# A change to a kernel

A Trainium2 kernel in raw Bass. Each change is traced through the code before it is run; then its result is given, and at the end why.

## The inputs

From the reference program:

~~~python
kernel_name = 'mk_conv_attn_hybrid_d4_conv_nchw512_r4_86b449'
~~~

The reference program's inputs, by name, type and shape:

~~~text
x: float32 [16, 128, 32, 32]
L0_conv_conv_w: float32 [128, 8, 3, 3]
L0_conv_bn1_gamma: float32 [128]
L0_conv_bn1_beta: float32 [128]
L0_conv_bn2_gamma: float32 [128]
L0_conv_bn2_beta: float32 [128]
L0_conv_prelu_a: float32 [128]
L1_conv_w_qkv: float32 [384, 128]
L1_conv_w_dw: float32 [384, 1, 5, 5]
L1_conv_w_pw: float32 [48, 8, 8]
L1_conv_w_proj: float32 [128, 256]
L1_conv_bn_gamma: float32 [128]
L1_conv_bn_beta: float32 [128]
L2_attn_wq_s: float32 [128, 128]
L2_attn_wk_s: float32 [128, 128]
L2_attn_wv_r: float32 [128, 32]
L2_attn_wq_r: float32 [128, 128]
L2_attn_wk_ret: float32 [16, 16]
L2_attn_w_out: float32 [128, 128]
L2_ffn_router_w: float32 [11, 128]
L2_ffn_W1: float32 [6, 128, 341]
L2_ffn_b1: float32 [6, 341]
L2_ffn_W2: float32 [6, 341, 128]
L2_ffn_b2: float32 [6, 128]
L3_attn_Wq: float32 [128, 4096]
L3_attn_bq: float32 [4096]
L3_attn_Wk: float32 [128, 1024]
L3_attn_bk: float32 [1024]
L3_attn_Wv: float32 [128, 1024]
L3_attn_bv: float32 [1024]
L3_attn_Wo: float32 [1024, 128]
L3_attn_bo: float32 [128]
L3_ffn_gate_w: float32 [1, 128, 8]
L3_ffn_experts: float32 [8, 128, 128]
~~~

## The kernel

This version passes the check below. Parts that the changes do not touch are left out, as marked.

~~~python
from contextlib import ExitStack
import concourse.bass as bass
from concourse import mybir
F32 = mybir.dt.float32
BF16 = mybir.dt.bfloat16
ALU = mybir.AluOpType
ACT = mybir.ActivationFunctionType
AX = mybir.AxisListType
C = 128
B = 16
HW = 32
N = HW * HW
T = B * N
CH = 512
NCH = T // CH
EPS = 1e-5
class Chain:
    def __init__(self, eng, sem, base=0):
        self.eng, self.sem, self.base, self.n = eng, sem, base, 0
    def __call__(self, ins):
        self.n += 1
        ins.then_inc(self.sem, 1)
        self.eng.wait_ge(self.sem, self.base + self.n)
class Mem:
# ... lines 25 to 33 left out
    def sb(self, name, shape, dt=F32):
        return self.ctx.enter_context(self.nc.sbuf_tensor(f"{self.tag}_{name}", shape, dt))
    def ps(self, name, shape, dt=F32):
        return self.ctx.enter_context(self.nc.psum_tensor(f"{self.tag}_{name}", shape, dt))
    def sem(self, name):
        self.sems.append(self.nc.alloc_semaphore(f"{self.tag}_{name}"))
        return self.sems[-1]
# ... lines 41 to 54 left out
        s = m.sem("step")
# ... lines 56 to 73 left out
def phase_conv(nc, K, D, X):
    P = HW + 2
    TAPS = 9
    CIN = 8
    NW = CIN * TAPS
    with Mem(nc, "conv") as m:
        Y = m.sb("Y", [C, T])
# ... lines 81 to 101 left out
        rg_ready, s1_ready, s2_ready, sw_ready = (m.sem(x) for x in ("rg_ready", "s1_ready", "s2_ready", "sw_ready"))
# ... lines 103 to 117 left out
            def _(sp):
                for q in range(4):
                    sp.dma_start(X[:, q * 4 * N:(q + 1) * 4 * N].rearrange("c (b n) -> c b n", n=N),
                                 D["x"][4 * q:4 * q + 4].rearrange("b c n -> c b n")).then_inc(x_in[q], 16)
                with sp.Fori(0, B) as b:
                    sp.wait_ge(acc_saved, 2 * b + 4)
                    sp.dma_start(D["conv"][:, bass.ds(b * N, N)], Y[:, bass.ds(b * N, N)]).then_inc(y_out, 16)
                sp.wait_ge(y_out, 16 * B)
# ... lines 126 to 295 left out
        for t, (py, px) in enumerate(PATTERN):
# ... lines 297 to 305 left out
def wait_if(eng, sem, value):
    if not isinstance(value, int) or value > 0:
        eng.wait_ge(sem, value)
# ... lines 309 to 322 left out
TAPS = 25
# ... lines 324 to 330 left out
def phase_linatt(nc, K, D, X):
    with Mem(nc, "la") as m:
# ... lines 333 to 368 left out
        w_in = m.sem("w_in")
# ... lines 370 to 406 left out
        with nc.Block() as block:
            @block.sync
            def _(sp):
                def residual(b):
                    for h in range(2):
                        wait_if(sp, x_final, 2 * b + h - 1)
                        sp.dma_start(res[h][:, :], D["conv"][:, bass.ds(b * N + h * CH, CH)]).then_inc(res_in[h], 16)
# ... lines 414 to 598 left out
            def _(v):
# ... lines 600 to 602 left out
                def sums(b):
                    for h in range(2):
                        v.wait_ge(linear, 2 * b + h + 1)
                        v.scalar_tensor_tensor(res[h][:, :], half(b, h), resid[:, bass.ds(b, 1)], res[h][:, :], ALU.mult, ALU.add)\
                         .then_inc(summed, 1)
                    for h in range(2):
                        v.wait_ge(summed, 4 * b + h + 1)
                        v.tensor_tensor(half(b, h), half(b, h), res[h][:, :], ALU.add).then_inc(summed, 1)
# ... lines 611 to 620 left out
                v.wait_ge(w_in, 80)
# ... lines 622 to 697 left out
            def _(a):
                def lines(b):
                    a.wait_ge(shift_ready, b + 1)
                    for h in range(2):
                        a.wait_ge(res_in[h], 16 * b + 16)
                        a.activation(res[h][:, :], res[h][:, :], ACT.Identity, bias=shift[:, :],
                                     scale=resid[:, 2 * B + 1:2 * B + 2]).then_inc(linear, 1)
                def negatives(b):
                    for h in range(2):
                        a.wait_ge(summed, 4 * b + h + 3)
                        a.activation(res[h][:, :], res[h][:, :], ACT.Relu, scale=-1.0).then_inc(negative, 1)
# ... lines 709 to 712 left out
                def project(b, u):
                    n = acc_project(b)
                    for c in range(6):
# ... lines 716 to 723 left out
                        a.copy(interior(u, p, 16 * h, 16), acc[(c + 2) % 4][:, :].rearrange("c (y x) -> c y x", x=HW)).then_inc(acc_saved, 1)
                def chunk(b, c, last):
# ... lines 726 to 730 left out
                    else:
                        if h == 0:
                            wait_if(a, tp_ready, tp_aggregate(b - 1, False) + 2 * part + 2 if not isinstance(b, int) or b else 0)
                        a.copy(agg[:, part, cols], acc[c][:, :]).then_inc(acc_saved, 1)
                def work(step, b, last):
                    if step[0] == "tp":
# ... lines 737 to 744 left out
                        else:
                            a.copy(vT[:, lo:hi, 0:C], tp[c % 2][:, 0:hi - lo, :]).then_inc(tp_saved, 1)
                    elif step[0] == "nr":
                        h = step[1]
                        a.wait_ge(rb_ready, 2 * b + h + 1)
                        for z in range(2):
                            wait_if(a, o_ready, 4 * b + 2 * h + z - 1)
                            a.copy(recs[z][:, :], rb[z][:, :]).then_inc(recs_ready, 1)
                    elif step[0] == "y":
# ... lines 754 to 757 left out
                        a.copy(y[h][:, :], yp[:, :]).then_inc(y_saved, 1)
# ... lines 759 to 778 left out
def phase_linatt_norm(nc, K, D, X):
    with Mem(nc, "lan") as m:
# ... lines 781 to 784 left out
        S, T0, V = (cv[:, i:i + 1] for i in range(3))
# ... lines 786 to 789 left out
        W = 2 * N
        NT = T // W
        with nc.Block() as block:
            @block.sync
            def _(sp):
                def load(k, u):
                    sp.dma_start(y[u][:, :], D["proj"][:, bass.ds(k * W, W)]).then_inc(y_in[u], 16)
                load(0, 0)
                load(1, 1)
                with sp.Fori(1, NT // 2) as i:
                    for u in range(2):
                        sp.wait_ge(sum_ready, 2 * i + u - 1)
                        load(2 * i + u, u)
            @block.gpsimd
            def _(g):
                for i, name in enumerate(("bn_gamma", "bn_beta")):
                    g.dma_start(par[:, i:i + 1], col(D["L1_conv_" + name])).then_inc(par_in, 16)
                g.wait_ge(var_ready, 1)
                step = Chain(g, pool)
                rsqrt_eps(g, step, K, S, mv[:, 1:2], EPS)
                g.sem_inc(s_ready, 1)
# ... lines 811 to 827 left out
            def _(a):
                a.wait_ge(coef_ready, 1)
                with a.Fori(0, NT // 2) as i:
                    for u in range(2):
                        a.wait_ge(y_in[u], 16 * i + 16)
                        a.activation(y[u][:, :], y[u][:, :], ACT.Identity, bias=T0, scale=S).then_inc(lin_ready, 1)
def over(eng, total, step, r=2, peel=1):
    for n in range(r * peel):
        step(n, n % r, False)
    with eng.Fori(peel, total // r - 1) as i:
        for u in range(r):
            step(r * i + u, u, False)
    for n in range(total - r, total):
        step(n, n % r, n == total - 1)
def ahead(n, r=2):
    return not isinstance(n, int) or n + r < NCH
class LayerNorm:
    def __init__(self, m, K, X, r=2):
        self.K, self.X, self.r = K, X, r
        self.xs = [m.sb(f"ln_xs{u}", [C, CH]) for u in range(r)]
        self.xt = [m.sb(f"ln_xt{u}", [C, 4, C]) for u in range(r)]
        self.st = [m.sb(f"ln_st{u}", [C, 4, 6]) for u in range(r)]
        self.mv = [m.sb(f"ln_mv{u}", [C, 4, 2]) for u in range(r)]
        self.ab = [m.sb(f"ln_ab{u}", [C, 2, 4]) for u in range(r)]
        self.front = [m.ps(f"ln_front{u}", [C, 4, C]) for u in range(r)]
        self.back = m.ps("ln_back", [C, CH])
        self.staged = [m.sem(f"ln_staged{u}") for u in range(r)]
        self.front_ready, self.stat, self.mv_ready, self.gp, self.ab_ready, self.xt_ready, self.back_ready, self.saved = (
            m.sem("ln_" + x) for x in ("front_ready", "stat", "mv_ready", "gp", "ab_ready", "xt_ready", "back_ready", "saved"))
    def sync(self, sp, n, u):
        wait_if(sp, self.front_ready, n - self.r + 1)
        sp.dma_start(self.xs[u][:, :], self.X[:, bass.ds(n * CH, CH)]).then_inc(self.staged[u], 16)
    def tensor_front(self, pe, n, u):
        pe.wait_ge(self.staged[u], (16 // self.r) * (n - u) + 16)
        wait_if(pe, self.xt_ready, n - self.r + 1)
        for r in range(4):
            last = pe.transpose(self.front[u][:, r, :], self.xs[u][:, r * C:(r + 1) * C], self.K["ident"][:, :])
        last.then_inc(self.front_ready, 1)
    def tensor_back(self, pe, n, u):
        pe.wait_ge(self.xt_ready, n + 1)
        wait_if(pe, self.saved, n)
        for r in range(4):
            last = pe.transpose(self.back[:, r * C:(r + 1) * C], self.xt[u][:, r, :], self.K["ident"][:, :])
# ... lines 871 to 882 stand in the diff
    def gpsimd(self, g, n, u):
        g.wait_ge(self.mv_ready, n + 1)
        wait_if(g, self.xt_ready, n - self.r + 1)
        rstd, shift = self.ab[u][:, 0, :], self.ab[u][:, 1, :]
        g.tensor_tensor(rstd, self.mv[u][:, :, 1], self.K["eps"][:, :], ALU.add).then_inc(self.gp, 1)
        g.wait_ge(self.gp, 3 * n + 1)
        g.tensor_tensor(rstd, rstd, self.K["neghalf"][:, 0:4], ALU.pow).then_inc(self.gp, 1)
        g.wait_ge(self.gp, 3 * n + 2)
        g.tensor_tensor(shift, self.mv[u][:, :, 0], rstd, ALU.mult).then_inc(self.gp, 1)
        g.wait_ge(self.gp, 3 * n + 3)
        g.tensor_tensor(shift, shift, self.K["negone"][:, :], ALU.mult).then_inc(self.ab_ready, 1)
    def scalar(self, a, n, u, used=None):
        a.wait_ge(self.ab_ready, n + 1)
        wait_if(a, self.back_ready, n - self.r + 1)
        if used is not None:
            used(n, u)
        for r in range(4):
            last = a.activation(self.xt[u][:, r, :], self.front[u][:, r, :], ACT.Identity,
                                bias=self.ab[u][:, 1, r:r + 1], scale=self.ab[u][:, 0, r:r + 1])
        last.then_inc(self.xt_ready, 1)
    def vector_save(self, v, n, out):
        v.wait_ge(self.back_ready, n + 1)
        v.tensor_copy(out, self.back[:, :]).then_inc(self.saved, 1)
SH = 8
DH = 16
RH = 2
# ... lines 909 to 914 left out
def phase_attn_prep(nc, K, D, X):
    R = 4
    with Mem(nc, "ap") as m:
        ln = LayerNorm(m, K, X)
# ... lines 919 to 929 left out
        w_in, pool, m_ready, w_ready, wu_mm = (m.sem(x) for x in ("w_in", "pool", "m_ready", "w_ready", "wu_mm"))
# ... lines 931 to 935 left out
        with nc.Block() as block:
            @block.sync
            def _(sp):
                for dst, src in ((wq, "wq_s"), (wk, "wk_s"), (wqr, "wq_rT"), (wkr, "wk_retT")):
                    sp.dma_start(dst[:, :], D[src]).then_inc(w_in, 16)
                sp.dma_start(wuv[:, C:C + RVW], D["wv_r"]).then_inc(w_in, 16)
# ... lines 942 to 948 left out
                for w in range(R):
                    sp.wait_ge(z_out[w], 16 * NCH // R)
                    sp.wait_ge(u_out[w], 16 * NCH // R)
# ... lines 952 to 962 left out
                def step(n, w, last):
                    ln.gpsimd(g, n, w % 2)
                    if not isinstance(n, int) or n > 1:
                        lows(n - 2, (w - 2) % R)
# ... lines 967 to 970 left out
            def _(pe):
# ... lines 972 to 974 left out
                pe.wait_ge(w_in, 80)
                def step(n, u, last):
# ... lines 977 to 979 left out
                    pe.wait_ge(ln.saved, n + 1)
# ... lines 981 to 993 left out
            def _(v):
                step = Chain(v, vec)
                v.wait_ge(w_in, 80)
# ... lines 997 to 1001 left out
                def step(n, w, last):
                    u = w % 2
                    wait_if(v, uv_ready, 2 * n - 2)
                    ln.vector_save(v, n, xc[u][:, :])
                    if not isinstance(n, int) or n > 0:
                        results(n - 1, (w - 1) % R)
                    if ahead(n):
                        ln.vector_stats(v, n + 2, u)
# ... lines 1010 to 1024 left out
            def _(a):
                def step(n, w, last):
# ... lines 1027 to 1032 left out
                    for z in range(2):
                        a.wait_ge(z_ready, 2 * n + z + 1)
                        wait_if(a, z_out[w], 16 // R * (n - w))
                        a.activation(part[w][:, z, 0, :], pz[z][:, :], ACT.Copy, scale=SCALE if z == 0 else 1.0).then_inc(high, 1)
                def mids(n, w):
                    for z in range(2):
                        a.wait_ge(left1, 2 * n + z + 1)
                        a.copy(part[w][:, z, 1, :], left[w][z][:, :]).then_inc(mid, 1)
# ... lines 1041 to 1093 left out
def phase_attn(nc, K, D, X):
# ... lines 1095 to 1099 left out
    with Mem(nc, "at") as m:
# ... lines 1101 to 1104 left out
        sums = m.sb("sums", [C, 4, CH])
# ... lines 1106 to 1118 left out
        S = [m.ps(f"S{u}", [C, CH]) for u in range(RING)]
        num = m.ps("num", [C, CH])
        den = m.ps("den", [C, CH])
        w_in, const_ready = m.sem("w_in"), m.sem("const_ready")
# ... lines 1123 to 1132 left out
        post_step, sim_ready, e_ready, esum_ready, rsum_ready, out_ready = (
            m.sem(x) for x in ("post_step", "sim_ready", "e_ready", "esum_ready", "rsum_ready", "out_ready"))
# ... lines 1135 to 1140 left out
        def side_at(b, what, last=False):
# ... lines 1142 to 1153 left out
        def side_free(b, at):
# ... lines 1155 to 1158 left out
            before = SIDE0 if is_first(b) else SIDE3 if tail else SIDE1 if isinstance(b, int) and b == 1 else SIDE2
# ... lines 1160 to 1164 left out
        with nc.Block() as block:
# ... lines 1166 to 1217 left out
            def _(g):
# ... lines 1219 to 1225 left out
                def retrieve(b, h, part, tokens):
# ... lines 1227 to 1230 left out
                    pv = prod[:, :, :].rearrange("p i (s r d) -> p (i s) r d", r=RH, d=DH)
# ... lines 1232 to 1367 left out
            def _(v):
                def drain(w, b, u, at, bank):
# ... lines 1370 to 1430 left out
            def _(a):
# ... lines 1432 to 1450 left out
                def softmax2(job):
# ... lines 1452 to 1455 left out
                    a.activation(sim[:, :, :], sim[:, :, :], ACT.Exp, scale=-SCALE).then_inc(e_ready, 1)
                def slot(b, u, last):
# ... lines 1458 to 1460 left out
                    for k in range(STEPS):
                        saved = None
                        if k % 8 < 2 and (k >= 8 or not first):
                            saved = (b, k // 8 - 1, k % 8) if k >= 8 else (b - 1, 3, k % 8)
# ... lines 1465 to 1476 left out
def phase_norm(nc, K, X, Y, tag, tokens=None, sums=None, early=None):
    with Mem(nc, tag) as m:
        R = 4
        ln = LayerNorm(m, K, X, R)
        tok_out = [m.sem(f"tok_out{u}") for u in range(R)]
        with nc.Block() as block:
            @block.sync
            def _(sp):
                over(sp, NCH, lambda n, u, last: ln.sync(sp, n, u), R)
            @block.gpsimd
            def _(g):
                over(g, NCH, lambda n, u, last: ln.gpsimd(g, n, u), R)
            @block.scalar
            def _(a):
                def step(n, u, last):
# ... lines 1492 to 1494 left out
                    wait_if(a, tok_out[u], 16 // R * (n - u))
                    ln.scalar(a, n, u)
                    a.wait_ge(ln.xt_ready, n + 1)
                    a.dma_start(tokens[bass.ds(n * CH, CH), :].rearrange("(r p) c -> p r c", p=C), ln.xt[u][:, :, :])\
                     .then_inc(tok_out[u], 16)
# ... lines 1500 to 1502 left out
                if tokens is not None:
                    for u in range(R):
                        a.wait_ge(tok_out[u], 16 * NCH // R)
            @block.tensor
            def _(pe):
                def step(n, u, last):
                    ln.tensor_back(pe, n, u)
                    if ahead(n, R):
                        ln.tensor_front(pe, n + R, u)
                for n in range(R):
                    ln.tensor_front(pe, n, n)
                over(pe, NCH, step, R)
            @block.vector
            def _(v):
                def step(n, u, last):
                    if sums is None:
                        ln.vector_save(v, n, Y[:, bass.ds(n * CH, CH)])
                    else:
                        v.wait_ge(ln.back_ready, n + 1)
                        v.tensor_scalar(Y[:, bass.ds(n * CH, CH)], ln.back[:, :], 1.0, None, ALU.mult, ALU.add,
                                        accum_out=sums[:, bass.ds(n, 1)]).then_inc(ln.saved, 1)
# ... lines 1524 to 1541 left out
def phase_router(nc, K, D, sums, wcol, b2w):
    with Mem(nc, "rt") as m:
# ... lines 1544 to 1560 left out
        w_in, vec, pe_s, act, rev_ready = (m.sem(x) for x in ("w_in", "vec", "pe", "act", "rev_ready"))
        mean_ready, max_ready, wt_ready, w11_ready, ew_ready = (
            m.sem(x) for x in ("mean_ready", "max_ready", "wt_ready", "w11_ready", "ew_ready"))
        NM, SUM, V1, V2, R1, S = (cv[:, i:i + 1] for i in range(6))
        with nc.Block() as block:
            @block.sync
            def _(sp):
                for dst, src in ((rw, "router_wT"), (pwx, "pwx"), (pw6, "pw6"), (b2, "ffn_b2")):
                    sp.dma_start(dst[:, :], D[src]).then_inc(w_in, 16)
            @block.gpsimd
            def _(g):
                g.iota(rev[:, :], pattern=[[-1, NP11]], base=NP11, channel_multiplier=0,
                       allow_small_or_imprecise_dtypes=True).then_inc(rev_ready, 1)
            @block.tensor
            def _(pe):
                pe.wait_ge(w_in, 64)
# ... lines 1577 to 1579 left out
                pe.transpose(pt[:, :], t1[:, :], K["ident"][0:B, 0:B]).then_inc(pe_s, 1)
# ... lines 1581 to 1587 left out
            def _(a):
                a.wait_ge(max_ready, 1)
                a.activation(p[:, :], pl[:, :], ACT.Exp, bias=NM, accum_out=SUM).then_inc(act, 1)
# ... lines 1591 to 1627 left out
def phase_ffn(nc, K, D, X, Y, wcol, b2w):
    R = 4
    LEAD = 2
    with Mem(nc, "ff") as m:
# ... lines 1632 to 1638 left out
        w_in, w2_ready, h_mm, h_ready, h_used, o_mm, x_ready = (
            m.sem(x) for x in ("w_in", "w2_ready", "h_mm", "h_ready", "h_used", "o_mm", "x_ready"))
        ITEMS = 2 * FT
        with nc.Block() as block:
            @block.sync
            def _(sp):
                sp.dma_start(w1[:, :, :], D["W1"]).then_inc(w_in, 16)
                sp.dma_start(w2[:, :, :], D["W2"]).then_inc(w_in, 16)
                sp.dma_start(b1[:, :], D["b1"]).then_inc(w_in, 16)
            @block.tensor
            def _(pe):
                pe.wait_ge(w_in, 48)
# ... lines 1651 to 1655 left out
                def batch(b, u, last):
                    pe.wait_ge(w2_ready, b + 1)
                    for j in range(ITEMS):
# ... lines 1659 to 1663 left out
                        if f == 0:
                            wait_if(pe, x_ready, 2 * b + half - 1)
# ... lines 1666 to 1672 left out
            def _(a):
                a.wait_ge(w_in, 48)
# ... lines 1675 to 1682 left out
            def _(v):
                v.wait_ge(w_in, 48)
                def scale(b, u):
                    wait_if(v, h_used, ITEMS * (b - 1))
                    v.tensor_tensor(w2s[u][:, :, :], w2[:, :, :],
                                    wcol[:, :, bass.ds(b, 1)].to_broadcast([C, FT, C]), ALU.mult).then_inc(w2_ready, 1)
                def batch(b, u, last):
                    for half in range(2):
                        v.wait_ge(h_used, ITEMS * b + FT * (half + 1))
                        xb = X[:, bass.ds(b * N + half * CH, CH)]
                        v.scalar_tensor_tensor(xb, po[half][:, :], b2w[:, bass.ds(b, 1)], xb, ALU.add, ALU.add)\
                         .then_inc(x_ready, 1)
                        if half == 0 and not last:
                            scale(b + 1, 1 - u)
                scale(0, 0)
                over_batches(v, batch)
G8 = 8
H4 = 4
def gqa_weights(m):
    W = {"wk": m.sb("wk", [C, G8, C]), "wqT": m.sb("wqT", [C, G8 * H4, C]), "wvT": m.sb("wvT", [C, G8, C]),
         "wo": m.sb("wo", [C, G8, C]), "bkT": m.sb("bkT", [C, G8]), "bvT": m.sb("bvT", [C, G8]),
         "bqT": m.sb("bqT", [C, G8 * H4]), "bo": m.sb("bo", [C, 1])}
    return W, m.sem("w_in")
def gqa_load(eng, D, W, w_in):
    for dst, src in (("wk", "Wk"), ("wqT", "WqT"), ("wvT", "WvT"), ("wo", "Wo")):
# ... lines 1708 to 1714 stand in the diff
        wk, wqT, wvT, wo = (W[x] for x in ("wk", "wqT", "wvT", "wo"))
        bkT, bvT, bqT, bo = (W[x] for x in ("bkT", "bvT", "bqT", "bo"))
        xsum = m.sb("xsum", [C, B])
        ksum = m.sb("ksum", [C, G8, B])
        bk_ = m.sb("bqk", [C, GH, B])
        sw = m.sb("sw", [C, B, GH])
        sb_ = m.sb("sbias", [C, B, GH])
# ... lines 1722 to 1736 stand in the diff
        k_mm, vo_mm, sw_mm, sb_mm, bvo_mm = (m.sem(x) for x in ("k_mm", "vo_mm", "sw_mm", "sb_mm", "bvo_mm"))
        sw_ready, sb_ready = m.sem("sw_ready"), m.sem("sb_ready")
        y_in = [m.sem("y_in0"), m.sem("y_in1")]
        s_mm, sub_ready, e_ready, w_ready, ws_mm, a_ready, o_mm, x_ready, dstep = (
            m.sem(x) for x in ("s_mm", "below_max", "e_ready", "w_ready", "ws_mm", "a_ready", "o_mm", "x_ready", "dstep"))
# ... lines 1742 to 1754 stand in the diff
                pe.wait_ge(xs_ready, 1)
                for g in range(G8):
                    last = pe.matmul(pc[:, g * B:(g + 1) * B], wk[:, g, :], xsum[:, :], start=True, stop=True)
                last.then_inc(k_mm, 1)
                for g in range(G8):
                    last = pe.matmul(pv[g // 4][:, g % 4, :], wvT[:, g, :], wo[:, g, :], start=True, stop=True)
                last.then_inc(vo_mm, 1)
                pe.wait_ge(ks_ready, 1)
                for i in range(GH):
                    last = pe.matmul(pa[:, i * B:(i + 1) * B], wqT[:, i, :], ksum[:, i // H4, :], start=True, stop=True)
                last.then_inc(sw_mm, 1)
                pe.wait_ge(ks_ready, 2)
                pe.matmul(pc[:, :], K["ones"][:, :], bk_[:, :, :].rearrange("p i b -> p (i b)"), start=True, stop=True).then_inc(sb_mm, 1)
                for g in range(G8):
                    last = pe.matmul(pws[:, 0, g:g + 1], wo[:, g, :], bvT[:, g:g + 1], start=True, stop=True)
                last.then_inc(bvo_mm, 1)
                pe.wait_ge(sw_ready, 1)
# ... lines 1772 to 1805 stand in the diff
                v.wait_ge(w_in, 128)
                step0(v.reduce_sum(xsum[:, :], sums[:, :].rearrange("c (b h) -> c b h", h=2), AX.X))
                v.sem_inc(xs_ready, 1)
                step0(v.tensor_scalar(bkT[:, :], bkT[:, :], float(N), None, ALU.mult))
                v.wait_ge(k_mm, 1)
                step0(v.tensor_tensor(ksum[:, :, :], pc[:, 0:G8 * B].rearrange("p (g b) -> p g b", b=B),
                                      bkT[:, :].rearrange("p (g o) -> p g o", o=1).to_broadcast([C, G8, B]), ALU.add))
                v.sem_inc(ks_ready, 1)
                for g in range(G8):
                    last = v.tensor_tensor(bk_[:, g * H4:(g + 1) * H4, :],
                                           ksum[:, g:g + 1, :].to_broadcast([C, H4, B]),
                                           bqT[:, g * H4:(g + 1) * H4].rearrange("p (g o) -> p g o", o=1).to_broadcast([C, H4, B]), ALU.mult)
                step0(last)
                v.sem_inc(ks_ready, 1)
                step0(v.memset(base[:, 0:C], 0.0))
                step0(v.tensor_copy(base[:, C:C + 1], bo[:, :]))
                v.wait_ge(vo_mm, 1)
                for h in range(2):
                    step0(v.tensor_copy(vo[:, 4 * h:4 * h + 4, 0:C], pv[h][:, :, :]))
                for dst, src, mm, ready in ((sw, pa, sw_mm, sw_ready), (sb_, pc, sb_mm, sb_ready)):
                    v.wait_ge(mm, 1)
                    for h in range(H4):
                        step0(v.tensor_copy(dst[:, :, h * G8:(h + 1) * G8],
                                            src[:, :].rearrange("p (g h b) -> p h b g", h=H4, b=B)[:, h, :, :]))
# ... lines 1830 to 1848 stand in the diff
                    st(v.reduce_sum(wsum[:, :], pws[:, :, :].rearrange("p t (h g) -> p g (t h)", g=G8), AX.X))
                    wait_if(v, o_mm, 2 * b - 2)
                    for g in range(G8):
                        st(v.scalar_tensor_tensor(A[u][:, :], vo[:, g, :], wsum[:, g:g + 1], A[u][:, :] if g else base[:, :],
                                                  ALU.mult, ALU.add))
                    v.sem_inc(a_ready, 1)
                def residual(b, u):
                    for h in range(2):
                        v.wait_ge(o_mm, 2 * b + h + 1)
# ... lines 1858 to 1878 stand in the diff
NT = T // C
CLIP = 1e-10
def phase_route(nc, K, D, Y, ids, places, ws):
    with Mem(nc, "sk") as m:
        gw = m.sb("gw", [C, 32])
        gT = [m.sb(f"gT{u}", [C, CH]) for u in range(2)]
        G = m.sb("G", [C, NT, E8])
        GE = m.sb("GE", [C, E8, NT])
        tmp = m.sb("tmp", [C, NT, E8])
        tmpE = m.sb("tmpE", [C, E8, NT])
# ... lines 1889 to 1898 left out
        earlier = m.sb("earlier", [C, C])
# ... lines 1900 to 1908 left out
        need, need_here, first, end = (m.sb(x, [C, 1]) for x in ("need", "need_here", "first", "end"))
# ... lines 1910 to 1949 left out
        with nc.Block() as block:
            @block.sync
            def _(sp):
                sp.wait_ge(const_ready, 1)
                sp.dma_start(gw[:, 0:E8], D["gate_w"]).then_inc(g_in, 16)
                sp.wait_ge(const_ready, 2)
                for k in range(NT // 16):
                    sp.dma_start(D["res"].rearrange("(p t) c -> p t c", p=C)[:, 16 * k:16 * k + 16, :],
                                 zeros[:, :, :]).then_inc(zero_out, 16)
                sp.wait_ge(zero_out, 16 * (NT // 16))
# ... lines 1960 to 1974 left out
            def _(pe):
                pe.wait_ge(g_in, 16)
                def step(n, u, last):
                    wait_if(pe, g_copied, n - 1)
                    for j in range(4):
                        done = pe.matmul(pp[u][32 * j:32 * j + 32, :], gw[:, :],
                                         Y[:, bass.ds((4 * n + j) * CH, CH)], start=True, stop=True)
                    done.then_inc(g_mm, 1)
                    if not isinstance(n, int) or n:
                        tokens(n - 1, 1 - u)
                def tokens(n, u):
# ... lines 1986 to 1993 left out
                for i in range(ITERS):
                    pe.wait_ge(part_ready, i + 1)
                    pe.matmul(pr, K["ones"][:, :], part[:, :], start=True, stop=True).then_inc(sum_mm, 1)
# ... lines 1997 to 2030 left out
            def _(a):
                def step(n, u, last):
                    a.wait_ge(g_mm, n + 1)
                    wait_if(a, g_tp, n - 1)
                    a.copy(gT[u][:, :], pp[u]).then_inc(g_copied, 1)
                over(a, NG4, step)
                a.wait_ge(cgT_ready, 2)
                a.copy(cgL[:, CH:N], cgT[:, 1, :]).then_inc(cgL_ready, 1)
                a.wait_ge(chosen_ready, 1)
                a.copy(chosen_b[:, :], chosen[:, :]).then_inc(chosen_copied, 1)
                a.wait_ge(rank_ready, 1)
                a.copy(rank_b[:, :], rank[:, :]).then_inc(rank_copied, 1)
            @block.vector
            def _(v):
                step = Chain(v, vec)
                step(v.reduce_sum(emask[:, :], K["ident"][:, :].rearrange("p (s e) -> p e s", e=E8), AX.X))
                v.tensor_copy(same_e[:, :].rearrange("p (s e) -> p s e", e=E8),
                              emask[:, :].rearrange("p (o e) -> p o e", o=1).to_broadcast([C, 16, E8])).then_inc(masks_ready, 1)
# ... lines 2049 to 2144 left out
def phase_experts(nc, K, D, X, ids, places, ws):
    TI = N // C
    with Mem(nc, "ex") as m:
# ... lines 2148 to 2159 left out
        x_mm, x_ready = m.sem("x_mm"), m.sem("x_ready")
        with nc.Block() as block:
# ... lines 2162 to 2173 left out
            def _(sp):
                sp.dma_start(ew[:, :, :], D["experts"]).then_inc(e_in, 16)
                sp.wait_ge(added, 16 * E8)
                def step(b, u, last):
                    wait_if(sp, x_mm, 2 * b - 6)
                    sp.dma_start(rows[u][:, :, :], D["res"].rearrange("(p t) c -> p t c", p=C)[:, bass.ds(b * TI, TI), :])\
                      .then_inc(rows_in[u], 16)
                over(sp, B, step, 4)
            @block.tensor
            def _(pe):
                for e in range(E8):
                    pe.wait_ge(got_in, 16 * E8)
                    wait_if(pe, t_saved, e - 1)
                    pe.transpose(pt[e % 2][:, :], got[:, e, :], K["ident"][:, :]).then_inc(t_ready, 1)
# ... lines 2188 to 2192 left out
                def step(b, u, last):
                    pe.wait_ge(rows_in[u], 4 * (b - u) + 16)
                    for h in range(2):
                        wait_if(pe, x_ready, 2 * b + h - 3)
                        for r in range(4):
                            done = pe.transpose(px[u % 2][h][:, r, :], rows[u][:, 4 * h + r, :], K["ident"][:, :])
                        done.then_inc(x_mm, 1)
                over(pe, B, step, 4)
            @block.vector
            def _(v):
# ... lines 2203 to 2208 left out
                def step(b, u, last):
                    for h in range(2):
                        v.wait_ge(x_mm, 2 * b + h + 1)
                        xb = X[:, bass.ds(b * N + h * CH, CH)]
                        v.tensor_tensor(xb, xb, px[u][h][:, :, :].rearrange("p r c -> p (r c)"), ALU.add).then_inc(x_ready, 1)
                over(v, B, step)
            @block.scalar
            def _(a):
                def step(b, u, last):
                    a.wait_ge(x_ready, 2 * b + 2)
                    a.dma_start(D["out"][bass.ds(b, 1)].rearrange("o c n -> c (o n)"), X[:, bass.ds(b * N, N)]).then_inc(out[u], 16)
                over(a, B, step)
                for u in range(2):
                    a.wait_ge(out[u], 16 * B // 2)
def build(nc, D):
    with ExitStack() as ctx:
        def sb(name, shape, dt=F32):
            return ctx.enter_context(nc.sbuf_tensor(name, shape, dt))
        K = {"ident": sb("ident", [C, C]), "ones": sb("ones", [C, C]),
             "neghalf": sb("neghalf", [C, C]), "mask8": sb("mask8", [C, C]),
             "eps": sb("eps", [C, 4]), "negone": sb("negone", [C, 4]),
             "stats": sb("bnstats", [C, NCH, 6]), "resid": sb("resid", [C, 2 * B + 2])}
        X = sb("X", [C, T])
        D["conv"] = nc.dram_tensor("conv", [C, T], F32).ap()
        D["proj"] = nc.dram_tensor("proj", [C, T], F32).ap()
        D["qk"] = nc.dram_tensor("qk", [2, 3, C, T], BF16).ap()
        D["tokens"] = nc.dram_tensor("tokens", [T, C], F32).ap()
        D["res"] = nc.dram_tensor("res", [T, C], F32).ap()
        D["u"] = nc.dram_tensor("u", [C, T // C, C + RVW], F32).ap()
        phase_constants(nc, K)
        phase_conv(nc, K, D, X)
        phase_linatt(nc, K, D, X)
        phase_linatt_norm(nc, K, D, X)
        phase_attn_prep(nc, K, D, X)
        phase_attn(nc, K, D, X)
        with Mem(nc, "ffn") as m:
            Y = m.sb("Y", [C, T])
            wcol, b2w = m.sb("wcol", [C, FT, B]), m.sb("b2w", [C, B])
            sums = m.sb("sums", [C, NCH])
# ... lines 2248 to 2264 stand in the diff
    import numpy as np
    x = {k: np.asarray(v) for k, v in inputs.items()}
    w = x["L0_conv_conv_w"]
    out = {"x": x["x"].reshape(B, C, N),
           "conv_w": w.reshape(C, 72),
           "conv_wt": np.tile(w.reshape(C, 8, 9).transpose(1, 2, 0), (16, 1, 1))}
    for k in ("bn1_gamma", "bn1_beta", "bn2_gamma", "bn2_beta", "prelu_a"):
        out["L0_conv_" + k] = x["L0_conv_" + k]
    out["w_qkvT"] = x["L1_conv_w_qkv"].reshape(16, 3, 8, C).transpose(3, 1, 0, 2).reshape(C, 3, C)
    w = x["L1_conv_w_proj"].reshape(C, 2, C).transpose(2, 1, 0)
# ... lines 2275 to 2282 left out
    out["wq_rT"] = x["L2_attn_wq_r"].T
    out["wk_retT"] = np.tile(x["L2_attn_wk_ret"].T, (8, 8))
    out["router_wT"] = x["L2_ffn_router_w"].T
# ... lines 2286 to 2290 left out
    out["b1"] = np.pad(x["L2_ffn_b1"].reshape(-1), (0, pad)).reshape(FT, C).T
    out["W2"] = np.pad(x["L2_ffn_W2"].reshape(E6 * F, C), ((0, pad), (0, 0))).reshape(FT, C, C).transpose(1, 0, 2)
    out["Wk"] = x["L3_attn_Wk"].reshape(C, G8, C)
# ... lines 2294 to 2308 left out
    arrays, D = {}, {}
    for name, a in data.items():
        arrays[f"in_{name}_dram"] = a
        D[name] = nc.dram_tensor(f"in_{name}_dram", a.shape, mybir.dt.from_np(a.dtype), kind="ExternalInput").ap()
# ... lines 2313 to 2316 left out
~~~

## The check

Each version is built for the chip and then run in the instruction-level simulator with its race detector on. The run must end, and the outputs must be finite and agree with the reference within bounds. A version can fail by a data race, a semaphore race, a deadlock, NaN or inf, wrong values, a read of memory that it has not written, or a refusal by the build. The simulator fills memory that was never written with NaN and refuses most reads of bytes that still belong to an earlier tile. The race detector takes semaphore waits and drains, with what follows from them, as order. Queue order serves between TensorE's matmuls and transposes, except in the row-tile case below; on another engine it does not order a compute instruction's write after an earlier compute instruction's read, whatever the distance. It also counts as data races, when nothing orders them, two engines on one PSUM bank and 32-partition quadrant, reads included; two matmuls from different row tiles of one tiling mode into one bank and quadrant; and two Pool instructions in which different Q7 cores both read or both write the same 16 partitions, the cores being counted from each operand's start partition. A wait on an engine's compute instruction covers its earlier compute instructions. Most reads of SBUF or PSUM bytes last written under another tensor's name are refused, padding included.

## Change 1, to the kernel above

~~~diff
--- before.py
+++ after.py
@@ -871,12 +871,12 @@
         last.then_inc(self.back_ready, 1)
     def vector_stats(self, v, n, u):
         v.wait_ge(self.front_ready, n + 1)
+        wait_if(v, self.ab_ready, n - self.r + 1)
         for r in range(4):
             last = v.bn_stats(self.st[u][:, r, :], self.front[u][:, r, :])
         last.then_inc(self.stat, 1)
         v.wait_ge(self.stat, 1)
         v.wait_ge(self.stat, n + 1)
-        wait_if(v, self.ab_ready, n - self.r + 1)
         for r in range(4):
             last = v.bn_aggr(self.mv[u][:, r, :], self.st[u][:, r, :])
         last.then_inc(self.mv_ready, 1)
@@ -1708,7 +1708,7 @@
         eng.dma_start(W[dst][:, :, :], D[src]).then_inc(w_in, 16)
     for name in ("bkT", "bvT", "bqT", "bo"):
         eng.dma_start(W[name][:, :], D[name]).then_inc(w_in, 16)
-def phase_gqa(nc, K, D, X, Y, W, w_in, sums):
+def phase_gqa_norm(nc, K, D, X, Y, W, w_in, sums, tokens):
     GH = G8 * H4
     TL = N // C
     with Mem(nc, "gq") as m:
@@ -1722,15 +1722,17 @@
         vo = m.sb("vo", [C, G8, C + 1])
         base = m.sb("base", [C, C + 1])
         ys = [m.sb(f"ys{u}", [C, N]) for u in range(2)]
-        sc = m.sb("sc", [C, TL, GH])
+        sc = [m.sb(f"sc{u}", [C, TL, GH]) for u in range(2)]
         red = m.sb("red", [C, TL * H4])
         wsum = m.sb("wsum", [C, G8])
         A = [m.sb(f"A{u}", [C, C + 1]) for u in range(2)]
         top = m.sb("top", [C, TL * H4])
-        pa = m.ps("pa", [C, CH])
+        ln = LayerNorm(m, K, X, 2)
+        pa, pv = ln.back, ln.front
         pc = m.ps("pc", [C, CH])
-        pv = [m.ps(f"pv{h}", [C, 4, C]) for h in range(2)]
-        psc = m.ps("psc", [C, TL, GH])
+        back = [ln.back, pc]
+        tok_out = [m.sem("tok_out0"), m.sem("tok_out1")]
+        psc = m.ps("psc", [C, 2, TL, GH])
         pws = m.ps("pws", [C, TL, GH])
         po = [m.ps(f"po{h}", [C, CH]) for h in range(2)]
         vec, xs_ready, ks_ready = (m.sem(x) for x in ("vec", "xs_ready", "ks_ready"))
@@ -1742,13 +1744,53 @@
         NW = 3 + 1 + G8
         def y_count(b, u):
             return (b // 2 + 1) * 16 if isinstance(b, int) else 8 * b + (16 - 8 * u)
+        def among(n):
+            return not isinstance(n, int) or 0 <= n < NCH
+        def pipeline(eng, step, drain):
+            for s in range(4):
+                step(s, s % 2, False)
+            with eng.Fori(2, B // 2 - 2) as i:
+                for u in range(2):
+                    step(2 * i + u, u, False)
+            for s in range(B - 4, B + drain):
+                step(s, s % 2, s >= B - 1)
+        def before(b, end):
+            return not isinstance(b, int) or b < end
         with nc.Block() as block:
             @block.sync
             def _(sp):
-                def step(b, u, last):
+                def images(b, u):
                     wait_if(sp, s_mm, b - 1)
                     sp.dma_start(ys[u][:, :], Y[:, bass.ds(b * N, N)]).then_inc(y_in[u], 16)
-                over(sp, B, step)
+                def chunk_in(n, u):
+                    if isinstance(n, int) and n < 2:
+                        sp.wait_ge(x_ready, n + 1)
+                    else:
+                        sp.wait_ge(ln.mv_ready, n - 1)
+                    sp.dma_start(ln.xs[u][:, :], X[:, bass.ds(n * CH, CH)]).then_inc(ln.staged[u], 16)
+                def chunk_out(n, u):
+                    sp.wait_ge(ln.xt_ready, n + 1)
+                    sp.dma_start(tokens[bass.ds(n * CH, CH), :].rearrange("(r p) c -> p r c", p=C), ln.xt[u][:, :, :])\
+                      .then_inc(tok_out[u], 16)
+                def step(s, u, last):
+                    if before(s + 3, B):
+                        images(s + 3, 1 - u)
+                    if among(2 * s - 2):
+                        chunk_in(2 * s - 2, 0)
+                    if among(2 * s - 5):
+                        chunk_out(2 * s - 5, 1)
+                    if among(2 * s - 1):
+                        chunk_in(2 * s - 1, 1)
+                    if among(2 * s - 4):
+                        chunk_out(2 * s - 4, 0)
+                for b in range(3):
+                    images(b, b % 2)
+                pipeline(sp, step, 3)
+                for u in range(2):
+                    sp.wait_ge(tok_out[u], 16 * NCH // 2)
+            @block.gpsimd
+            def _(g):
+                over(g, NCH, lambda n, u, last: ln.gpsimd(g, n, u))
             @block.tensor
             def _(pe):
                 pe.wait_ge(w_in, 128)
@@ -1772,34 +1814,66 @@
                 pe.wait_ge(sb_ready, 1)
                 def scores(b, u):
                     pe.wait_ge(y_in[u], y_count(b, u))
-                    wait_if(pe, sub_ready, b)
-                    pe.matmul(psc[:, :, :], K["ident"][:, :], sb_[:, bass.ds(b, 1), :].to_broadcast([C, TL, GH]),
+                    wait_if(pe, sub_ready, b - 1)
+                    pe.matmul(psc[:, u, :, :], K["ident"][:, :], sb_[:, bass.ds(b, 1), :].to_broadcast([C, TL, GH]),
                               start=True, stop=False)
                     for t in range(TL):
-                        last = pe.matmul(psc[:, t, :], ys[u][:, t * C:(t + 1) * C], sw[:, bass.ds(b, 1), :].rearrange("p o g -> p (o g)"),
+                        last = pe.matmul(psc[:, u, t, :], ys[u][:, t * C:(t + 1) * C], sw[:, bass.ds(b, 1), :].rearrange("p o g -> p (o g)"),
                                          start=False, stop=(t == TL - 1))
                     last.then_inc(s_mm, 1)
-                def sums(b):
+                def sums(b, u):
                     pe.wait_ge(w_ready, b + 1)
-                    pe.matmul(pws[:, :, :], K["ones"][:, :], sc[:, :, :], start=True, stop=True).then_inc(ws_mm, 1)
+                    pe.matmul(pws[:, :, :], K["ones"][:, :], sc[u][:, :, :], start=True, stop=True).then_inc(ws_mm, 1)
                 scores(0, 0)
-                sums(0)
                 scores(1, 1)
-                def step(b, u, last):
-                    if not isinstance(b, int) or b + 2 < B:
-                        scores(b + 2, u)
+                sums(0, 0)
+                def outputs(b, u):
                     pe.wait_ge(a_ready, b + 1)
                     for h in range(2):
                         wait_if(pe, x_ready, 2 * b - 1 + h)
                         pe.matmul(po[h][:, :], A[u][:, 0:C], Y[:, bass.ds(b * N + h * CH, CH)], start=True, stop=True).then_inc(o_mm, 1)
-                    if not last:
-                        sums(b + 1)
-                over(pe, B, step)
+                def channels(n, u):
+                    pe.wait_ge(ln.xt_ready, n + 1)
+                    wait_if(pe, ln.saved, n - 1)
+                    for r in range(4):
+                        last = pe.transpose(back[u][:, r * C:(r + 1) * C], ln.xt[u][:, r, :], K["ident"][:, :])
+                    last.then_inc(ln.back_ready, 1)
+                def step(s, u, last):
+                    if before(s + 2, B):
+                        scores(s + 2, u)
+                    if among(2 * s - 4):
+                        ln.tensor_front(pe, 2 * s - 4, 0)
+                    if among(2 * s - 6):
+                        channels(2 * s - 6, 0)
+                    if before(s, B):
+                        outputs(s, u)
+                    if among(2 * s - 3):
+                        ln.tensor_front(pe, 2 * s - 3, 1)
+                    if among(2 * s - 5):
+                        channels(2 * s - 5, 1)
+                    if before(s + 1, B) and not last:
+                        sums(s + 1, 1 - u)
+                pipeline(pe, step, 3)
             @block.scalar
             def _(a):
-                with a.Fori(0, B) as b:
+                def powers(b, u):
                     a.wait_ge(sub_ready, b + 1)
-                    a.activation(sc[:, :, :], sc[:, :, :], ACT.Exp, scale=C ** -0.5).then_inc(e_ready, 1)
+                    a.activation(sc[u][:, :, :], sc[u][:, :, :], ACT.Exp, scale=C ** -0.5).then_inc(e_ready, 1)
+                def normal(n, u, save_n):
+                    if among(save_n):
+                        a.wait_ge(ln.back_ready, save_n + 1)
+                    if among(n):
+                        wait_if(a, tok_out[u], 8 * (n - u))
+                        ln.scalar(a, n, u)
+                    if among(save_n):
+                        a.copy(Y[:, bass.ds(save_n * CH, CH)], back[u][:, :]).then_inc(ln.saved, 1)
+                def step(s, u, last):
+                    if before(s + 1, B) and not last:
+                        powers(s + 1, 1 - u)
+                    normal(2 * s - 5, 1, 2 * s - 7)
+                    normal(2 * s - 4, 0, 2 * s - 6)
+                powers(0, 0)
+                pipeline(a, step, 4)
             @block.vector
             def _(v):
                 step0 = Chain(v, vec)
@@ -1830,19 +1904,19 @@
                     v.sem_inc(ready, 1)
                 v.wait_ge(bvo_mm, 1)
                 step0(v.tensor_copy(vo[:, :, C], pws[:, 0, 0:G8]))
-                scv = sc[:, :, :].rearrange("p t (h g) -> p (t h) g", g=G8)
-                pscv = psc[:, :, :].rearrange("p t (h g) -> p (t h) g", g=G8)
-                def below_max(b, st):
+                scv = [x[:, :, :].rearrange("p t (h g) -> p (t h) g", g=G8) for x in sc]
+                pscv = [psc[:, u, :, :].rearrange("p t (h g) -> p (t h) g", g=G8) for u in range(2)]
+                def below_max(b, u, st):
                     v.wait_ge(s_mm, b + 1)
-                    st(v.reduce_max(top[:, :], pscv, AX.X))
-                    wait_if(v, ws_mm, b)
-                    v.tensor_tensor(scv, pscv, top[:, :].rearrange("p (t o) -> p t o", o=1).to_broadcast([C, TL * H4, G8]),
+                    st(v.reduce_max(top[:, :], pscv[u], AX.X))
+                    wait_if(v, ws_mm, b - 1)
+                    v.tensor_tensor(scv[u], pscv[u], top[:, :].rearrange("p (t o) -> p t o", o=1).to_broadcast([C, TL * H4, G8]),
                                     ALU.subtract).then_inc(sub_ready, 1)
-                def weights(b, st):
+                def weights(b, u, st):
                     v.wait_ge(e_ready, b + 1)
-                    st(v.reduce_sum(red[:, :], scv, AX.X))
+                    st(v.reduce_sum(red[:, :], scv[u], AX.X))
                     st(v.reciprocal(red[:, :], red[:, :]))
-                    v.tensor_tensor(scv, scv, red[:, :].rearrange("p (t o) -> p t o", o=1).to_broadcast([C, TL * H4, G8]),
+                    v.tensor_tensor(scv[u], scv[u], red[:, :].rearrange("p (t o) -> p t o", o=1).to_broadcast([C, TL * H4, G8]),
                                     ALU.mult).then_inc(w_ready, 1)
                 def mixing(b, u, st):
                     v.wait_ge(ws_mm, b + 1)
@@ -1858,21 +1932,27 @@
                         xb = X[:, bass.ds(b * N + h * CH, CH)]
                         v.scalar_tensor_tensor(xb, po[h][:, :], A[u][:, C:C + 1], xb, ALU.add, ALU.add).then_inc(x_ready, 1)
                 st = Chain(v, dstep)
-                below_max(0, st)
-                weights(0, st)
+                below_max(0, 0, st)
+                weights(0, 0, st)
                 FIRST = st.n
-                def step(b, u, last):
-                    st = Chain(v, dstep, NW * b + FIRST)
-                    if not last:
-                        below_max(b + 1, st)
-                    if not isinstance(b, int) or b:
-                        residual(b - 1, 1 - u)
-                    mixing(b, u, st)
-                    if not last:
-                        weights(b + 1, st)
+                def step(s, u, last):
+                    if not isinstance(s, int) or s:
+                        residual(s - 1, 1 - u)
+                    st = Chain(v, dstep, NW * s + FIRST)
+                    if before(s + 1, B):
+                        below_max(s + 1, 1 - u, st)
+                    if before(s, B):
+                        mixing(s, u, st)
+                    if before(s + 1, B):
+                        weights(s + 1, 1 - u, st)
                         assert st.n == NW
-                over(v, B, step)
-                residual(B - 1, 1)
+                    if among(2 * s - 4):
+                        ln.vector_stats(v, 2 * s - 4, 0)
+                    if among(2 * s - 3):
+                        ln.vector_stats(v, 2 * s - 3, 1)
+                pipeline(v, step, 1)
+                for n in range(NCH - 2, NCH):
+                    ln.vector_stats(v, n, n % 2)
 E8 = 8
 ITERS = 8
 TOP = N // E8
@@ -2248,17 +2328,15 @@
             phase_norm(nc, K, X, Y, "n2", sums=sums)
             phase_router(nc, K, D, sums, wcol, b2w)
             phase_ffn(nc, K, D, X, Y, wcol, b2w)
-        with Mem(nc, "gqa") as m:
+        with Mem(nc, "late") as m:
             Y = m.sb("Y", [C, T])
-            sums = m.sb("sums", [C, NCH])
-            W, w_in = gqa_weights(m)
-            phase_norm(nc, K, X, Y, "n3", sums=sums, early=lambda a: gqa_load(a, D, W, w_in))
-            phase_gqa(nc, K, D, X, Y, W, w_in, sums)
-        with Mem(nc, "moe") as m:
-            Y = m.sb("Y", [C, T])
+            with Mem(nc, "gqa") as mg:
+                sums = mg.sb("sums", [C, NCH])
+                W, w_in = gqa_weights(mg)
+                phase_norm(nc, K, X, Y, "n3", sums=sums, early=lambda a: gqa_load(a, D, W, w_in))
+                phase_gqa_norm(nc, K, D, X, Y, W, w_in, sums, D["tokens"])
             ids, places = (m.sb(x, [C, E8], mybir.dt.int32) for x in ("ids", "places"))
             ws = m.sb("ws", [C, E8])
-            phase_norm(nc, K, X, Y, "n4", D["tokens"])
             phase_route(nc, K, D, Y, ids, places, ws)
             phase_experts(nc, K, D, X, ids, places, ws)
 def layout(inputs):
~~~

### Trace

1. Diff inventory.
- `vector_stats`: the `ab_ready` wait moves above `bn_stats`; touches `st`, `mv`.
- `phase_gqa_norm`: gains `tokens`.
- Buffers: `sc` becomes two tiles. A LayerNorm with r=2 is added. `pa` and `pv` alias `ln.back` and `ln.front`, and `back` pairs `ln.back` with `pc`. `psc` becomes `[C, 2, TL, GH]`.
- Helpers: `among`, `before` and `pipeline`.
- Sync: `images`, `chunk_in`, `chunk_out`; semaphores `y_in`, `staged`, `tok_out`.
- GpSimd: 32 calls of `ln.gpsimd`.
- Tensor: `scores` waits for `sub_ready` b-1 instead of b; `channels` and `tensor_front` are added.
- Scalar: `powers` and `normal`, which saves into Y.
- Vector: `below_max` and `weights` take u; `residual` comes first in a step; stats come at its end.
- `build`: one Y is shared, and the n4 `phase_norm` call goes.

2. `vector_stats`. For n=2 the wait is `ab_ready` >= 1, so `gpsimd(0)` has finished reading `mv[0]`. The wait now precedes both writes, and `stat >= n+1` still stands before `bn_aggr`. This strengthens the order. With R=4 the wait asks for n-3. `gpsimd(n-4)` needs only `mv_ready` n-3 and `xt_ready` n-7, both earlier, so no cycle arises.

3. PSUM space. `front` takes 2 banks, `back` 1, `pc` 1. `psc` takes 2*8*32*4 = 2048 B, exactly one bank. `pws` is 1024 B (at most 1 bank) and `po` takes 2. That is at most 8 banks, so it fits. The tiles allocated before `psc` are all 2048 B, so both halves of `psc` lie in one bank.

4. SBUF. X and Y are 128 KiB and the weights about 28 KiB. `ys` is 8 KiB; `ln.xs` and `ln.xt` are 8 KiB; `sc` is 2 KiB; the rest is about 16 KiB. The total is near 190 KiB, well below 208 KiB.

5. Do the two halves of `psc` keep TensorE and VectorE apart? First trips: PE runs `scores(0, 0)`, then `scores(1, 1)`. The second waits for `y_in[1]` >= 16 and `wait_if(pe, sub_ready, b - 1)` with b-1 = 0, so no sub_ready wait is emitted. `images(1)` waits for `s_mm` >= 0, which is also no wait. VectorE runs `below_max(0, 0, st)` after `v.wait_ge(s_mm, 1)`, met by the last matmul of `scores(0)`. It then does `reduce_max` on `psc[:, 0]` while PE may write `psc[:, 1]`. Both cover all four quadrants of the same bank.

6. Could another wait order the pair in step 5? `scores(1)` could be held only by something VectorE signals after `below_max(0)`; PE's last such wait is `sb_ready` >= 1, which is earlier. `below_max(0)` could be held only by `s_mm` >= 2 or later PE progress, but it asks for 1. Nothing orders them.

7. A middle trip, s=5. PE begins with `scores(7, 1)`, waiting for `sub_ready` >= 6, which is `below_max(5)`. Its preceding `sums(5)` waited for `w_ready` >= 6, at the end of VectorE step 4. VectorE step 5 does `residual(4)`, needing `o_mm` 10 from PE step 4, then `below_max(6, 0)`, needing `s_mm` >= 7 from `scores(6)` in PE step 4. Thus `below_max(6)` reads half 0 while `scores(7)` writes half 1, unordered. The old wait `sub_ready >= b` would have asked for `below_max(6)` here. The Trainium skill's PSUM page says a TensorE write and a VectorE read of one bank and quadrant collide even at disjoint columns.

8. Does `start=True` on one half damage the other half's sum? It clears the bits of the whole bank, but PE runs matmuls in program order and `scores(b-1)` is complete by then. Data stay, so values survive; only the collision matters.

9. Circular waits in the pipeline. At step s, SP `chunk_in(2s-2)` waits for `mv_ready` 2s-3, from VectorE `vector_stats(2s-4)` in step s. That needs `tensor_front(2s-4)` of PE step s, whose input is `chunk_in(2s-4)` of SP step s-1. PE's `xt_ready` 2s-5 comes from ScalarE step s-1. ScalarE `scalar(2s-5)` needs stats of VectorE step s-1 and `back_ready` 2s-6 from PE step s-1. Each edge reaches earlier work, so no cycle appears.

10. Does `chunk_in` read X too early? Chunk 2 at s=2 needs `mv_ready` 1, from stats(0) in VectorE step 2, issued after `residual(1)`. `vector_stats` signals through later instructions whose completion covers the earlier ones. Chunk 30 at s=16 needs `mv_ready` 29, from stats(28), after `residual(15)`. Chunks 0 and 1 wait for `x_ready` 1 and 2. Ordered.

11. Tail and reuse. PE runs to s=18, giving `channels(30)` and `channels(31)`; ScalarE runs to s=19, saving chunk 31; stats 30 and 31 follow the VectorE loop. `tensor_front(n)` waits for `xt_ready` n-1, so `scalar(n-2)` has released `front[u]`. `channels(n)` waits for `saved` n-1, releasing `back[u]`. `tok_out[u]` >= 8(n-u) releases `xt[u]`. A Y save of chunk 2s-7 follows `outputs` of that batch through PE order and `back_ready`.

12. `sc[u]`: `below_max(b)` waits for `ws_mm` >= b-1, so `sums(b-2)` has read that tile; `powers(b)` waits for `sub_ready` b+1. This closes.

13. Weighing. The build has room, the waits make progress and values look right. The fault is the `psc` bank, shared by PE writes and VectorE reads with no order, first at `scores(1)` against `below_max(0)` and again on every steady trip. The forecast is a data race reported as a PSUM bank conflict.

Verdict before the run: it fails with a data race (chance of passing: 4 in 100).

### Result

The version failed with a data race.

~~~text
PsumBankConflict: PSUM bank conflict (core 0): DVE READ(gq_psc) and the earlier PE WRITE(gq_psc) both use PSUM bank 4, partitions 0-31, and nothing orders them: the earlier instruction is PE instruction #14226 and engine DVE is only synchronized with PE instructions through #14217.
Prior Instruction I-23290 :  PE Matmult out=[dt.float32@gq_psc_set+480:[[512, 128], [1, 32]]] in=[dt.float32@gq_sw_set+32:[[512, 128], [1, 32]], dt.float32@gq_ys1_set+896:[[1024, 128], [1, 128]]] start_tensor_calc=False stop_tensor_calc=True tile_size=(128, 128) tile_position=(0, 0)  update:S[gq_s_mm]++1
Current Instruction I-24102 : DVE TensorReduce wait:S[gq_s_mm]>=1 out=[dt.float32@gq_top_set:[[32, 128], [1, 32]]] in=[dt.float32@gq_psc_set:[[512, 128], [8, 32], [1, 8]]] op=AluOpType.max axis=AxisListType.X  update:S[gq_dstep]++1
~~~

## Trying a fix

Step 5 found this race: bank 4 holds both psc halves. I-23290 (#14226), at offset 480 = 256 + 7 * 32, ends scores(1); #14217, nine matmuls back, ends scores(0), all I-24102 awaits. Restoring sub_ready >= b orders every pair; another psc bank would exceed eight.

~~~diff
--- before.py
+++ after.py
@@ -1815,5 +1815,5 @@
                 def scores(b, u):
                     pe.wait_ge(y_in[u], y_count(b, u))
-                    wait_if(pe, sub_ready, b - 1)
+                    wait_if(pe, sub_ready, b)
                     pe.matmul(psc[:, u, :, :], K["ident"][:, :], sb_[:, bass.ds(b, 1), :].to_broadcast([C, TL, GH]),
                               start=True, stop=False)
~~~

scores(b) now starts after below_max(b-1), and below_max(b) already waits for scores(b), so the bank alternates in order. No cycle appears: PE step s asks for below_max(s+1) in VectorE step s, which needs only scores(s+1) and outputs(s-1) from PE step s-1. Buffers and counts stay. The remaining risk is a fault in the new normalisation pipeline that the first report hid; its PSUM and SBUF reuse waits close on a recount. Chance of passing: 88 in 100.

The patched version passed the check.

The run confirms that `sub_ready` >= b closes the race and that the normalisation pipeline passes with it; it was not run on a chip. The patch cures the fault but gives up the early start: `scores(s + 2)` waits for `below_max(s + 1)` again, so the second `psc` half buys no overlap. The forecast's "needs only scores(s+1) and outputs(s-1)" is incomplete: VectorE step s follows its step s-1 in the queue, and the stats there also need `tensor_front(2s-5)` from PE step s-1. No cycle follows.

## Why change 1 failed

The deciding rule is bank × quadrant, disjoint columns included; it stands in the Trainium skill's PSUM page and in the check's terms. The base kernel had one `psc`, and `wait_if(pe, sub_ready, b)` held `scores(b)` until `below_max(b-1)` had finished.

A chip would be harmed when the accesses overlap: the page reports `PSUM_COLLISION`, status 1004 and mostly wrong data for colliding reads.

The trace in hindsight. The deciding steps are 3, 5 and 6: one full bank, no wait on `scores(1)`, and no other order. The message confirms them and places `psc` in bank 4, which fits four 2048 B tiles before it. Step 7's steady-state pair, `scores(7)` against `below_max(6)`, recounts correctly from the waits but was not reported, as the check stopped at the first pair. Its words "at the end of VectorE step 4" are loose: two `vector_stats` calls follow `weights(5)` in that step, which changes nothing for the pair. The patched version's pass supports steps 9 to 12 on progress and reuse, with the one wait of `scores` made stricter.

To carry over. When a PSUM tile is split into two halves and the producer's wait is relaxed by one trip, add up the bytes: if both halves share a bank and a 32-partition quadrant, the TensorE write and the VectorE read of the other half still need an order between them.
